# A change to a kernel

A Trainium2 kernel in raw Bass. Each change is traced through the code before it is run; then its result is given, and at the end why.

## The inputs

From the reference program:

~~~python
kernel_name = 'mk_perceiver_d1_seqx_r8_d3f6a2'
~~~

The reference program's inputs, by name, type and shape:

~~~text
x: float32 [1, 128, 512]
ctx_4096: float32 [1, 2048, 512]
mask_BxSxS2_ff0: float32 [1, 128, 2048]
L0_xattn_wq: float32 [512, 4096]
L0_xattn_wk: float32 [512, 1024]
L0_xattn_wv: float32 [512, 1024]
L0_xattn_wo: float32 [4096, 512]
L0_attn_in_proj_w: float32 [18560, 512]
L0_attn_conv_w: float32 [10240, 1, 4]
L0_attn_conv_b: float32 [10240]
L0_attn_dt_bias: float32 [128]
L0_attn_A_log: float32 [128]
L0_attn_D: float32 [128]
L0_attn_norm_weight: float32 [8192]
L0_attn_out_proj_w: float32 [512, 8192]
L0_ffn_weight_quantized: int32 [131072]
L0_ffn_weight_scales: float32 [512, 32]
L0_ffn_weight_zero_points: int32 [512, 32]
L0_ffn_bias: float32 [512]
~~~

## The kernel

This version passes the check below. Parts that the changes do not touch are left out, as marked.

~~~python
from contextlib import ExitStack
import numpy as np
import concourse.bass as bass
from concourse import mybir
F32 = mybir.dt.float32
F32R = mybir.dt.float32r
F16 = mybir.dt.float16
I32 = mybir.dt.int32
ALU = mybir.AluOpType
ACT = mybir.ActivationFunctionType
X_AXIS = mybir.AxisListType.X
P = 128
DM = 512
KC = DM // P
SK = 2048
KB = SK // 512
KT = SK // P
G = 8
HG = 4
# ... lines 20 to 22 left out
HC = 8
PH = 64
NS = 128
MH = 128
TAPS = 4
BCC = 4
XT_TILES = INTER // P + 4 * BCC
NG = 8
QG = 32
PAIRS = (slice(0, KC // 2), slice(KC // 2, KC))
HALF_STEPS = KT // 2
HALVES = (slice(0, DM // 2), slice(DM // 2, DM))
EPS = 1e-5
HALF_SCALE = 2.0 ** 15
# ... lines 37 to 42 stand in the diff
def keep_wait_apart(eng):
    eng.nop(nofuse=True)
def build(nc, x, mask, ctx_t, rope_k_cos, rope_k_sin, rope_q_cos, rope_q_sin, wk, wv, wq, wo, w_dt, w_bc,
          w_hs, w_gate, w_out, conv_w, conv_b, dt_bias, a_log, d_skip, norm_w, q_packed, q_scale, q_zero,
          q_bias, out):
    with ExitStack() as whole:
        def sb(name, shape, dt=F32, scope=whole):
            return scope.enter_context(nc.sbuf_tensor(name, shape, dt))
        xres = sb("xres", [P, DM])
        for_q = ExitStack()
        qx_lo = sb("qx_lo", [P, KC, P], F32R, for_q)
        qx_hi = sb("qx_hi", [P, KC, P], F32R, for_q)
        for_q.close()
        xn = sb("xn", [P, DM])
# ... lines 57 to 99 left out
        wqo_hi = sb("wqo_hi", [P, KC, 512], F32R, attn)
# ... lines 101 to 105 left out
        wqo_raw = sb("wqo_raw", [P, KC, 512], F32, arriving)
# ... lines 107 to 109 left out
        wqo_lo = sb("wqo_lo", [P, KC, 512], F32R, attn)
# ... lines 111 to 124 left out
        attn_hi = sb("attn_hi", [P, HG, P], F32R, output)
        attn_lo = sb("attn_lo", [P, HG, P], F32R, output)
# ... lines 127 to 202 left out
        bank = [whole.enter_context(nc.psum_tensor(f"bank{i}", [P, 512], F32)) for i in range(8)]
        ring_a = bank[0:4]
        ring_b = bank[4:6]
        pv_bank, oq_bank = bank[6], bank[7]
        last_pv_bank = [pv_bank, ring_a[1]]
# ... lines 208 to 211 left out
        head_out_bank = [ring_a[0], ring_a[1], pv_bank, oq_bank]
# ... lines 213 to 227 left out
        names = """consts_ready rounded_ready mask_in bias_in wk_in wv_in
            wq_in wo_in out_stored xres_half_added norm_stats norm_agg norm_eps norm_rstd xn_ready xnT_mm xnT_ready
            qx_hi_ready qx_lo_ready first_wq_hi first_wq_lo wq_hi_ready wq_lo_ready wo_hi_ready wo_lo_ready
            attn_hi_ready attn_lo_ready ctx_hi_ready ctx_lo_ready wk_hi_ready wk_lo_ready wv_hi_ready wv_lo_ready
# ... lines 232 to 251 left out
        def _(sp):
# ... lines 253 to 256 left out
            def load_rope_k(b):
                blk = slice(b * 512, (b + 1) * 512)
                sp.dma_start(cos_k[:, blk], rope_k_cos[:, blk]).then_inc(rope_k_in[b], 16)
                sp.dma_start(sin_k[:, blk], rope_k_sin[:, blk]).then_inc(rope_k_in[b], 16)
            for i, two in enumerate(PAIRS):
                sp.dma_start(ctx_raw[:, 0, two, :], ctx_t[:, two, 0:512]).then_inc(first_ctx_in[i], 16)
            sp.dma_start(wqo_raw[:, :, :], wq[0]).then_inc(s["wq_in"], 16)
# ... lines 264 to 275 left out
            sp.dma_start(wqo_raw[:, :, :], wq[1]).then_inc(s["wq_in"], 16)
# ... lines 277 to 280 left out
            def turn_low(g, h):
                sp.wait_ge(s["low_half_ready"], HG * g + h + 1)
                keep_wait_apart(sp)
                sp.dma_start_transpose(halves[:, h, 1, :].rearrange("p (t q) -> p t q", q=P), halves[:, h, 0, :])\
                    .then_inc(turned_low[h % 2], 16)
            def turn_high(g, h):
                sp.wait_ge(turned_low[h % 2], 32 * g + 16 * (h // 2 + 1))
                keep_wait_apart(sp)
                sp.dma_start_transpose(halves[:, h, 0, :].rearrange("p (t q) -> p t q", q=P), high_half[h])\
                    .then_inc(s["turned_high"], 16)
            def reload_mask(g):
                sp.wait_ge(s["turned_high"], 16 * HG * (g + 1))
                sp.dma_start(mask_sb[:, :], mask).then_inc(s["mask_in"], 16)
# ... lines 294 to 320 stand in the diff
                sp.dma_start(decay[:, slot, :, :].rearrange("p h l -> p (h l)"),
                             decay_rows[c, :].partition_broadcast(P)).then_inc(decay_in[slot], 16)
            sp.wait_ge(s["vproj_ready"], KB * G)
            sp.dma_start(packed[:, :, :], q_packed).then_inc(s["dequant_in"], 16)
            sp.dma_start(scale_sb[:, :, :], q_scale).then_inc(s["dequant_in"], 16)
            sp.dma_start(zero_sb[:, :, :], q_zero).then_inc(s["dequant_in"], 16)
            for i in range(2):
                sp.dma_start(w_gate_sb[:, i, :, :], w_bc[i]).then_inc(gate_in[i], 16)
            sp.dma_start(w_dt_sb[:, :, :], w_dt).then_inc(s["small_in"], 16)
            for dst, src in ((dtb_bc, dt_bias), (alog_bc, a_log), (d_bc, d_skip)):
                sp.dma_start(dst[:, :], src.partition_broadcast(P)).then_inc(s["small_in"], 16)
            sp.dma_start(cw[:, :, :], conv_w).then_inc(s["small_in"], 16)
            sp.dma_start(cb[:, :], conv_b).then_inc(s["small_in"], 16)
# ... lines 334 to 339 left out
            sp.wait_ge(s["scores_ready"], HG * KB * G)
# ... lines 341 to 378 left out
            for i, cols in enumerate(HALVES):
                sp.wait_ge(s["ffn_added"], i + 1)
                sp.dma_start(out[:, cols], xres[:, cols]).then_inc(s["out_stored"], 16)
            sp.wait_ge(s["out_stored"], 32)
        @block.tensor
        def _(pe):
# ... lines 385 to 414 left out
            def project_q(g):
                if first_head(g):
                    pe.wait_ge(s["qx_lo_ready"], 1)
                for c in range(KC):
# ... lines 419 to 422 left out
                    last = pairs(oq_bank[:, :], qx_hi[:, c, :], qx_lo[:, c, :], wqo_hi[:, c, :], wqo_lo[:, c, :],
# ... lines 424 to 433 left out
            def project_qk_and_first_v(g):
# ... lines 435 to 440 left out
                project_v_block(g, 0)
            def project_v_block(g, b):
                if b == 0:
                    pe.wait_ge(s["wv_lo_ready"], g + 1)
                if not first_head(g):
                    pe.wait_ge(s["krope_mul"], KB * g + b + 1)
                elif b == 2:
                    pe.wait_ge(s["krope_mul"], 1)
                elif b == 3:
                    pe.wait_ge(s["v_copied"], 1)
                dst = first_v_bank[b] if first_head(g) else ring_a[b]
                for c in range(KC):
                    last = pairs(dst[:, :], wv_hi[:, c, :], wv_lo[:, c, :],
                                 ctx_hi[:, c, b * 512:(b + 1) * 512], ctx_lo[:, c, b * 512:(b + 1) * 512],
                                 c == 0, c == KC - 1)
                last.then_inc(s["vproj_ready"], 1)
            def transpose_v_block(g, b):
                pe.wait_ge(s["v_copied"], KB * g + b + 1)
                if b == 0:
                    pe.wait_ge(s["qT_lo_ready"], g + 1)
                if b >= 2:
                    pe.wait_ge(s["v_lo_ready"], KB * g + b - 1)
                for t in range(4):
                    dst = ring_b[b % 2][:, t * P:(t + 1) * P]
                    if first_head(g):
                        last = pe.transpose(dst, first_v[b][:, t * P:(t + 1) * P], ident[:, :])
                    else:
                        last = pe.transpose(dst.bitcast(F32R), rope_b_r[:, b % 2, t * P:(t + 1) * P], ident_r[:, :])
                last.then_inc(s["vT_mm"], 1)
# ... lines 470 to 476 left out
                                pe.wait_ge(s["xres_ready"], HG * g + 16 - HG + b + 1)
                            pe.wait_ge(s["k_lo_ready"], KB * g + b + 1)
                            pe.wait_ge(s["v_copied"], KB * g + b + 1)
                        else:
                            pe.wait_ge(s["scores_masked"], HG * KB * g + j - KB + 1)
                        pairs(ring_a[b][:, :], qT_hi[:, h, :], qT_lo[:, h, :], k_hi[:, b * 512:(b + 1) * 512],
                              k_lo[:, b * 512:(b + 1) * 512], True, True).then_inc(s["scores_ready"], 1)
                    if h == 0:
                        transpose_v_block(g, KB - 1)
            def spread_inverse_sums(hi, lo):
                pe.matmul(oq_bank[:, :].rearrange("p (h t) -> p h t", h=HG), ones_r[:, :], hi, start=True, stop=False)
                pe.matmul(oq_bank[:, :].rearrange("p (h t) -> p h t", h=HG), ones_r[:, :], lo, start=False, stop=True)\
                    .then_inc(s["bcast_mm"], 1)
# ... lines 490 to 501 stand in the diff
                    pe.wait_ge(s["probs_ready"], HG * (G - 1) + 2)
                    pe.wait_ge(s["v_lo_ready"], KB * G)
                elif u == HALF_STEPS:
                    pe.wait_ge(s["probs_ready"], HG * G - 1)
                    pe.wait_ge(s["last_exp"], KB)
                if u >= 2:
                    pe.wait_ge(s["pt_lo_ready"], KT * (G - 1) + u - 1)
                for j in range(4):
                    last = pe.transpose(ring_b[(u + 1) % 2][:, j * P:(j + 1) * P].bitcast(F32R),
                                        probs_r[:, 2 * pair + j % 2, (tile + j // 2) * P:(tile + j // 2 + 1) * P],
                                        ident_r[:, :])
                last.then_inc(s["pT_mm"], 1)
            def last_values(u):
                pair, step = u // HALF_STEPS, u % HALF_STEPS
                pe.wait_ge(s["pt_lo_ready"], KT * (G - 1) + u + 1)
                for j in range(2):
                    tile, cols = 2 * step + j, HALVES[j]
                    last = pairs(last_pv_bank[pair][:, 0:DM // 2], v_hi[:, tile, :], v_lo[:, tile, :],
                                 pt_hi[u % 3][:, cols], pt_lo[u % 3][:, cols], tile == 0, tile == KT - 1)
                if step == HALF_STEPS - 1:
# ... lines 522 to 528 stand in the diff
                if pair == 1:
                    last.then_inc(s["half_mm"], 1)
            def attend_last():
                for u in range(KT):
                    if u == 2:
                        pe.wait_ge(s["scores_masked"], HG * KB * G - KB + 1)
                        turn_identity(16, ring_a[0])
                    last_transpose(u)
                    if u == LAST_SPREAD:
                        pe.wait_ge(s["rounded_ready"], 1)
                        pe.wait_ge(s["diag_ready"], 1)
                        spread_inverse_sums(last_diag_hi, last_diag_lo)
                    if u >= 2:
                        last_values(u - 2)
                last_values(KT - 2)
                pe.wait_ge(s["wo_lo_ready"], G)
                last_project_out(0, 0)
                last_values(KT - 1)
                last_project_out(0, 1)
                turn_identity(6, ring_a[2])
                last_project_out(1, 0)
# ... lines 550 to 558 stand in the diff
            pe.wait_ge(s["rounded_ready"], 2)
            transpose_norm(1)
            turn_identity(14, bank[4])
            project_k_block(0, 0)
            project_q(0)
            project_k_block(0, 1)
            project_v_block(0, 0)
            transpose_q(0)
            project_k_block(0, 2)
            project_v_block(0, 1)
            project_v_block(0, 2)
            transpose_v_block(0, 0)
            project_k_block(0, 3)
            transpose_v_block(0, 1)
            project_v_block(0, 3)
            transpose_v_block(0, 2)
            with pe.Fori(0, G - 1) as g:
# ... lines 576 to 583 stand in the diff
            scores(G - 1)
            attend_last()
            transpose_norm(2)
            turn_identity(6, bank[4])
            pe.wait_ge(s["xnT_ready"], 1)
            pe.wait_ge(s["small_in"], 112)
            for c in range(KC):
                last = pe.matmul(dt_bank[:, 0:MH], xnT[:, c, :], w_dt_sb[:, c, :], start=c == 0, stop=c == KC - 1)
            last.then_inc(s["dt_mm"], 1)
            def project_transposed(dst, w, done):
                for t in range(4):
                    for c in range(KC):
                        last = pe.matmul(dst[:, t * P:(t + 1) * P], w[:, c, t * P:(t + 1) * P], xnT[:, c, :],
                                         start=c == 0, stop=c == KC - 1)
# ... lines 598 to 621 left out
            def last_out(i, half):
                n = CH // 2 - 1
                hi, lo = ((y_gT_hi, y_gT_lo), (y_last_hi, y_last_lo))[i]
                dst, cols = (bank[6], bank[0])[half], HALVES[half]
# ... lines 626 to 628 left out
                for t in range(4):
                    pe.wait_ge(s["ygT_lo_ready"], 4 * (2 * n + i) + t + 1)
                    last = pairs(dst[:, 0:DM // 2], hi[:, t, :], lo[:, t, :], w_out_hi[:, i, t, cols],
                                 w_out_lo[:, i, t, cols], i == 0 and t == 0, i == 1 and t == 3)
# ... lines 633 to 712 left out
            for g in range(G):
# ... lines 714 to 734 left out
            transpose_norm(3)
            for dst, cols in zip((bank[5], bank[0]), HALVES):
                for c in range(KC):
                    pe.wait_ge(s["xnT_ready"], 2 + c // 2)
                    pe.wait_ge(s["wT_ready"], c + 1)
                    last = pe.matmul(dst[:, 0:DM // 2], xnT[:, c, :], wT[:, c, cols], start=c == 0, stop=c == KC - 1)
                last.then_inc(s["ffn_mm"], 1)
        @block.scalar
        def _(act):
            def wq_high(g):
                act.wait_ge(s["wq_in"], 16 * (g + 1))
                act.activation(wqo_hi[:, :, :], wqo_raw[:, :, :], ACT.Copy).then_inc(s["wq_hi_ready"], 1)
            def wo_high(g):
                act.wait_ge(s["wo_in"], 16 * (g + 1))
# ... lines 749 to 756 stand in the diff
                    .then_inc(s["qT_hi_ready"], 1)
            def k_high(g, b):
                act.wait_ge(s["krope_add"], KB * g + b + 1)
                act.activation(k_hi[:, b * 512:(b + 1) * 512], rope_a[:, (b + 1) % 2, :], ACT.Copy)\
                    .then_inc(s["k_hi_ready"], 1)
            def q_and_k_high(g):
                k_high(g, 0)
                q_high(g)
                k_high(g, 1)
                wo_high(g - 1)
                k_high(g, 2)
                k_high(g, 3)
            def exps_and_halves(g):
                for h in range(HG):
                    act.wait_ge(s["neg_max_ready"], HG * g + h + 1)
                    act.activation(probs[:, h, :], probs[:, h, :], ACT.Exp, bias=neg_max[:, h:h + 1],
                                   accum_out=row_sum[:, h:h + 1]).then_inc(s["probs_ready"], 1)
                    act.wait_ge(s["probs_ready"], HG * g + h + 1)
                    if h == 2:
                        act.wait_ge(s["scores_masked"], HG * KB * (g + 1))
                    act.activation(high_half[h], probs[:, h, :], ACT.Copy, scale=HALF_SCALE)\
                        .then_inc(s["high_half_ready"], 1)
            def turned_high_parts(g):
                for t in range(KT):
                    if t == 0:
                        act.wait_ge(s["turned_high"], 16 * HG * (g + 1))
                    if t == 2:
                        act.wait_ge(s["k_lo_ready"], KB * (g + 2))
                    if t >= 3:
# ... lines 786 to 791 stand in the diff
                            .then_inc(s["inverse_ready"], 1)
                v_copy(g + 1, 1)
            def v_copy(g, b):
                act.wait_ge(s["vproj_ready"], KB * g + max(b, 2 * (b % 2)) + 1)
                act.wait_ge(s["krope_add"], KB * g + KB)
                if b == 1:
                    act.wait_ge(s["pv_step"], KT * g - 1)
                if b >= 2:
                    act.wait_ge(s["vT_mm"], KB * g + b - 1)
                act.activation(rope_b[:, b % 2, :], ring_a[b][:, :], ACT.Copy).then_inc(s["v_copied"], 1)
            def v_high(g, b):
                act.wait_ge(s["vT_mm"], KB * g + b + 1)
                act.activation(v_hi[:, 4 * b:4 * b + 4, :].rearrange("p t d -> p (t d)"), ring_b[b % 2][:, :],
                               ACT.Copy).then_inc(s["v_hi_ready"], 1)
            def v_rest(g):
# ... lines 807 to 813 stand in the diff
                h, blk = HG - 1, slice(b * 512, (b + 1) * 512)
                act.activation(probs[:, h, blk], probs[:, h, blk], ACT.Exp, bias=neg_max[:, h:h + 1],
                               accum_out=block_max[:, h, b:b + 1]).then_inc(s["last_exp"], 1)
            def last_exps():
                for h in range(HG - 1):
                    act.wait_ge(s["neg_max_ready"], HG * (G - 1) + h + 1)
                    act.activation(probs[:, h, :], probs[:, h, :], ACT.Exp, bias=neg_max[:, h:h + 1],
                                   accum_out=row_sum[:, h:h + 1]).then_inc(s["probs_ready"], 1)
            def last_attn_high(pair):
                act.wait_ge(s["attn_out_ready"], pair + 1)
                act.activation(attn_hi[:, 2 * pair:2 * pair + 2, :].rearrange("p h t -> p (h t)"),
                               probs[:, 1, 256 * pair:256 * (pair + 1)], ACT.Copy).then_inc(s["attn_hi_ready"], 1)
            def last_pt_high():
                for u in range(KT):
                    if u == 2:
                        act.wait_ge(s["k_lo_ready"], KB * G)
                    if u % 2 == 1 and u // 2 < KB:
                        if u == 1:
                            act.wait_ge(s["neg_max_ready"], HG * G)
                        last_exp_block(u // 2)
                    act.wait_ge(s["pT_mm"], u + 1)
                    act.activation(pt_hi[u % 3], ring_b[(u + 1) % 2][:, :], ACT.Copy).then_inc(s["pt_hi_ready"], 1)
                    if u == LAST_SPREAD:
                        act.wait_ge(s["bcast_mm"], 1)
                        act.activation(probs[:, 2, 0:512], oq_bank[:, :], ACT.Copy).then_inc(s["bcast_ready"], 1)
                    if u == KT - 2:
                        last_attn_high(0)
            def ctx_high(b, pieces=slice(0, KC)):
                act.activation(ctx_hi[:, pieces, b * 512:(b + 1) * 512], ctx_raw[:, b, pieces, :], ACT.Copy)\
# ... lines 843 to 846 left out
            act.activation(qx_hi[:, :, :].rearrange("p c t -> p (c t)"), oq_bank[:, :], ACT.Copy)\
# ... lines 848 to 851 left out
            for two, done in zip(PAIRS, (s["first_wq_hi"], s["wq_hi_ready"])):
                act.activation(wqo_hi[:, two, :], wqo_raw[:, two, :], ACT.Copy).then_inc(done, 1)
# ... lines 854 to 856 left out
            def first_v_copy(b):
                act.wait_ge(s["vproj_ready"], b + 1)
                act.wait_ge(s["ctx_lo_ready"], 2 * b + 2)
                act.activation(first_v[b], first_v_bank[b][:, :], ACT.Copy).then_inc(s["v_copied"], 1)
# ... lines 861 to 871 left out
            v_high(0, 0)
            k_high(0, 2)
            v_high(0, 1)
# ... lines 875 to 877 left out
            act.activation(rope_b[:, 1, :], first_v_bank[KB - 1][:, :], ACT.Copy).then_inc(s["v_copied"], 1)
            v_high(0, 2)
            with act.Fori(0, G - 1) as g:
                v_high(g, KB - 1)
# ... lines 882 to 887 left out
            v_high(G - 1, KB - 1)
# ... lines 889 to 892 left out
            act.activation(xnT[:, :, :].rearrange("p c t -> p (c t)"), oq_bank[:, :], ACT.Copy)\
                .then_inc(s["xnT_ready"], 1)
            act.wait_ge(s["xnT_ready"], 1)
            act.activation(xnT_hi[:, :, :], xnT[:, :, :], ACT.Copy).then_inc(s["xnT_hi_ready"], 1)
            act.wait_ge(s["small_in"], 112)
            act.activation(alog_bc[:, :], alog_bc[:, :], ACT.Exp).then_inc(s["neg_a"], 1)
            act.activation(same_step_bank[:, :].rearrange("p (h l) -> p h l", h=4),
                           ident[:, :].unsqueeze(1).broadcast_to([P, 4, P]), ACT.Copy).then_inc(s["same_step_ready"], 1)
# ... lines 901 to 904 left out
            for i in range(BCC):
# ... lines 906 to 914 left out
                if i == 2:
                    act.wait_ge(gate_in[0], 32)
                    act.activation(w_gate_hi[:, :, :], w_gate_sb[:, 0, :, :], ACT.Copy)\
# ... lines 918 to 923 left out
            def gate_high(n, i):
                act.wait_ge(gate_in[i], 16 * n + 32)
                act.activation(w_gate_hi[:, :, :], w_gate_sb[:, i, :, :], ACT.Copy).then_inc(s["gate_hi_ready"], 1)
            def out_high(n, i):
# ... lines 928 to 932 left out
                act.activation(w_out_hi[:, i, :, :], w_out_sb[:, i, :, :], ACT.Copy).then_inc(s["wout_hi_ready"], 1)
# ... lines 934 to 990 left out
            act.activation(squares[:, :], hs_bank(0, 1)[:, :], ACT.Copy).then_inc(s["second_hs_copied"], 1)
# ... lines 992 to 1000 left out
            def wT_copy(c):
                act.wait_ge(s["wT_mm"], c + 1)
                act.activation(wT[:, c, :], bank[1 + c][:, :], ACT.Copy).then_inc(s["wT_ready"], 1)
            for c in range(KC - 1):
                wT_copy(c)
            for half, cols in enumerate(HALVES):
                act.wait_ge(s["xnT_mm"], 3 + half)
                act.activation(xnT[:, PAIRS[half], :].rearrange("p c t -> p (c t)"),
                               (oq_bank, bank[6])[half][:, cols], ACT.Copy).then_inc(s["xnT_ready"], 1)
            wT_copy(KC - 1)
        @block.vector
        def _(dve):
            def half_stats(n, half):
                if n > 1:
                    dve.wait_ge(s["xres_half_added"], 2 * (n - 2) + half + 1)
                dve.bn_stats(stats[:, half, :], xres[:, HALVES[half]]).then_inc(s["norm_stats"], 1)
            def layer_norm(n, meanwhile=None):
# ... lines 1018 to 1022 left out
                dve.tensor_scalar(xn[:, :], xres[:, :], mean_var[:, 0:1], rstd[:, 0:1], ALU.subtract, ALU.mult)\
                    .then_inc(s["xn_ready"], 1)
            def k_rotate(g, b):
                blk, slot = slice(b * 512, (b + 1) * 512), (b + 1) % 2
# ... lines 1027 to 1041 left out
            def q_rotate(g):
                dve.wait_ge(s["qproj_ready"], g + 1)
                q = oq_bank[:, :].rearrange("p (h two d) -> p h two d", h=HG, two=2)
                qb = rope_b[:, 0, :].rearrange("p (h two d) -> p h two d", h=HG, two=2)
# ... lines 1046 to 1052 left out
                dve.tensor_tensor(rope_a[:, 0, :], rope_a[:, 0, :], rope_b[:, 0, :], ALU.add)\
                    .then_inc(s["qrope_add"], 1)
            def q_low(g):
                dve.wait_ge(s["qT_hi_ready"], g + 1)
                dve.tensor_tensor(qT_lo[:, :, :].rearrange("p h t -> p (h t)"), ring_b[0][:, :],
                                  qT_hi[:, :, :].rearrange("p h t -> p (h t)").bitcast(F32), ALU.subtract)\
                    .then_inc(s["qT_lo_ready"], 1)
            def low_half(g, h):
                dve.wait_ge(s["high_half_ready"], HG * g + h + 1)
                dve.scalar_tensor_tensor(halves[:, h, 0, :], probs[:, h, :], HALF_SCALE, high_half[h], ALU.mult,
                                         ALU.subtract).then_inc(s["low_half_ready"], 1)
            def q_and_k(g):
                low_half(g - 1, 0)
                low_half(g - 1, 1)
# ... lines 1067 to 1074 stand in the diff
            def v_low(g, b):
                dve.wait_ge(s["v_hi_ready"], KB * g + b + 1)
                dve.tensor_tensor(v_lo[:, 4 * b:4 * b + 4, :].rearrange("p t d -> p (t d)"), ring_b[b % 2][:, :],
                                  v_hi[:, 4 * b:4 * b + 4, :].rearrange("p t d -> p (t d)").bitcast(F32),
                                  ALU.subtract).then_inc(s["v_lo_ready"], 1)
            def row_max(g, h):
                dve.wait_ge(s["scores_masked"], HG * KB * g + KB * (h + 1))
                dve.tensor_reduce(neg_max[:, h:h + 1], block_max[:, h, :], X_AXIS, ALU.max, negate=True)\
                    .then_inc(s["neg_max_ready"], 1)
            def mask_scores(g):
                for h in range(HG):
                    for b in range(KB):
                        dve.wait_ge(s["mask_in"], 16 * (g + 1))
                        dve.wait_ge(s["scores_ready"], HG * KB * g + KB * h + b + 1)
# ... lines 1089 to 1095 left out
                    if h == 0:
                        v_low(g, KB - 1)
                row_max(g, HG - 1)
            first_three, fourth = slice(0, HG - 1), slice(HG - 1, HG)
# ... lines 1100 to 1102 left out
            def last_split_inverse(heads, count):
# ... lines 1104 to 1106 left out
                dve.tensor_tensor(inv_lo[:, heads], inv_sum[:, heads], inv_hi[:, heads].bitcast(F32), ALU.subtract)\
# ... lines 1108 to 1112 left out
            def last_sums_step(t):
                if t == 2:
                    dve.wait_ge(s["probs_ready"], HG * G - 1)
                    last_invert(first_three, G)
# ... lines 1117 to 1123 left out
                if t == 8:
                    dve.wait_ge(s["last_exp"], KB)
                    dve.tensor_reduce(row_sum[:, fourth], block_max[:, HG - 1, :], X_AXIS, ALU.add)\
                        .then_inc(s["last_sum_ready"], 1)
                    dve.wait_ge(s["last_sum_ready"], 1)
                    last_invert(fourth, G + 1)
                if t == 9:
                    last_split_inverse(fourth, 2)
                if t == 10:
                    last_diagonal(last_diag_hi, fourth, inv_sum)
                    dve.wait_ge(s["inv_lo_ready"], 2)
                    last_diagonal(last_diag_lo, fourth, inv_lo).then_inc(s["diag_ready"], 1)
            def last_scale_out(pair):
                two = slice(256 * pair, 256 * (pair + 1))
                dve.wait_ge(s["bcast_ready"], 1)
                dve.wait_ge(s["pv_ready"], 1 + pair)
                dve.tensor_tensor(probs[:, 1, two], last_pv_bank[pair][:, 0:DM // 2], probs[:, 2, two], ALU.mult)\
# ... lines 1141 to 1147 stand in the diff
                    .then_inc(s["attn_lo_ready"], 1)
            def inverse_sums(g):
                dve.wait_ge(s["probs_ready"], HG * (g + 1))
                if not (isinstance(g, int) and g == 0):
                    dve.wait_ge(s["qT_mm"], g + 2)
                dve.reciprocal(inv_sum, row_sum[:, :]).then_inc(s["inv_sum_ready"], 1)
            def turned_low_parts(g):
                for t in range(KT):
                    if t == 0:
                        for low in turned_low:
                            dve.wait_ge(low, 32 * (g + 1))
                        dve.wait_ge(s["turned_high"], 16 * HG * (g + 1))
                    if t >= 3:
                        dve.wait_ge(s["pv_step"], KT * g + t - 2)
                    dve.tensor_copy(pt_lo[t % 3].rearrange("p (h q) -> p h q", h=HG), halves[:, :, 1, t * P:(t + 1) * P])\
# ... lines 1163 to 1168 stand in the diff
                    dve.tensor_tensor(pt_lo[t % 3], ring_b[(t + 1) % 2][:, :], pt_hi[t % 3].bitcast(F32), ALU.subtract)\
                        .then_inc(s["pt_lo_ready"], 1)
                    last_sums_step(t)
                    if t == KT - 3:
                        last_scale_out(0)
                    if t == KT - 2:
                        last_attn_low(0)
            def add_head(g, h):
                dve.wait_ge(s["oproj_ready"], HG * g + h + 1)
                dve.wait_ge(s["xres_ready"], 16 + HG * g + h)
# ... lines 1179 to 1188 stand in the diff
            layer_norm(1)
            def ctx_low(b, i, pieces=slice(0, KC)):
                dve.wait_ge(s["ctx_hi_ready"], i)
                dve.tensor_tensor(ctx_lo[:, pieces, b * 512:(b + 1) * 512], ctx_raw[:, b, pieces, :],
                                  ctx_hi[:, pieces, b * 512:(b + 1) * 512].bitcast(F32), ALU.subtract)\
                    .then_inc(s["ctx_lo_ready"], 1)
            def first_k_rotate(b):
                dve.wait_ge(rope_k_in[b], 64 if b == 0 else 32)
                k_rotate(0, b)
            ctx_low(0, 1, PAIRS[0])
            dve.wait_ge(s["qx_hi_ready"], 1)
            dve.tensor_tensor(qx_lo[:, :, :].rearrange("p c t -> p (c t)"), oq_bank[:, :],
                              qx_hi[:, :, :].rearrange("p c t -> p (c t)").bitcast(F32), ALU.subtract)\
                .then_inc(s["qx_lo_ready"], 1)
            ctx_low(0, 2, PAIRS[1])
            for two, high, low in zip(PAIRS, ("first_wq_hi", "wq_hi_ready"), ("first_wq_lo", "wq_lo_ready")):
                dve.wait_ge(s[high], 1)
                dve.tensor_tensor(wqo_lo[:, two, :], wqo_raw[:, two, :], wqo_hi[:, two, :].bitcast(F32), ALU.subtract)\
# ... lines 1207 to 1210 left out
            q_rotate(0)
            ctx_low(2, 5, PAIRS[0])
            ctx_low(2, 6, PAIRS[1])
            first_k_rotate(0)
            q_low(0)
            first_k_rotate(1)
            ctx_low(3, 7)
            first_k_rotate(2)
            v_low(0, 0)
            first_k_rotate(3)
            v_low(0, 1)
            v_low(0, 2)
            with dve.Fori(0, G - 1) as g:
                mask_scores(g)
# ... lines 1225 to 1233 stand in the diff
                v_low(g + 1, 2)
            def low_digits():
                dve.wait_ge(s["dequant_in"], 48)
                dve.tensor_scalar(digits[:, :, :, 0], packed[:, :, :], 15, None, ALU.bitwise_and)\
                    .then_inc(s["digits_ready"], 1)
            def high_digits():
                dve.tensor_scalar(digits[:, :, :, 1], packed[:, :, :], 4, None, ALU.arith_shift_right)\
                    .then_inc(s["digits_ready"], 1)
            def subtract_zeros(rows):
                dve.wait_ge(s["digits_ready"], 2)
                for o in rows:
                    dve.tensor_tensor(levels[:, o, :].rearrange("p (g k) -> p g k", g=QG),
                                      digits[:, o, :, :].rearrange("p (g k) two -> p g (k two)", g=QG),
                                      zero_sb[:, o, :].unsqueeze(2).broadcast_to([P, QG, DM // QG]), ALU.subtract)\
                        .then_inc(s["digits_off"], 1)
            mask_scores(G - 1)
# ... lines 1250 to 1252 left out
            for half, src in enumerate((oq_bank, bank[0])):
                cols = HALVES[half]
                dve.wait_ge(s["half_mm"], half + 1)
                dve.tensor_tensor(xres[:, cols], xres[:, cols], src[:, 0:DM // 2], ALU.add)\
# ... lines 1257 to 1268 left out
            dve.tensor_tensor(xnT_lo[:, :, :], xnT[:, :, :], xnT_hi[:, :, :].bitcast(F32), ALU.subtract)\
# ... lines 1270 to 1323 left out
            def ygT_low(n, i, last_chunk=False):
                c = 2 * n + i
                for t in range(4):
# ... lines 1327 to 1329 left out
                    dve.scalar_tensor_tensor(lo[:, t, :], ygT_bank(t, c)[:, t * P:(t + 1) * P],
                                             nw[:, bass.ds(4 * c + t, 1)], hi[:, t, :].bitcast(F32),
                                             ALU.mult, ALU.subtract).then_inc(s["ygT_lo_ready"], 1)
# ... lines 1333 to 1414 left out
            for half, src in enumerate((bank[6], bank[0])):
                cols = HALVES[half]
                dve.wait_ge(s["half_mm"], half + 3)
                dve.scalar_tensor_tensor(xres[:, cols], src[:, 0:DM // 2], group_scale[:, 0:1], xres[:, cols],
# ... lines 1419 to 1423 left out
            dve.tensor_scalar(xn[:, :], xres[:, :], mean_var[:, 0:1], None, ALU.subtract).then_inc(s["xn_ready"], 1)
# ... lines 1425 to 1429 left out
            for half, src in enumerate((bank[5], bank[0])):
                cols = HALVES[half]
                dve.wait_ge(s["ffn_mm"], half + 1)
                dve.scalar_tensor_tensor(xres[:, cols], src[:, 0:DM // 2], rstd[:, 0:1], xres[:, cols], ALU.mult,
                                         ALU.add).then_inc(s["ffn_added"], 1)
        @block.gpsimd
        def _(pool):
            def norm_scale(n):
                pool.wait_ge(s["norm_agg"], n)
                pool.tensor_scalar(var_eps[:, :], mean_var[:, 1:2], EPS, None, ALU.add).then_inc(s["norm_eps"], 1)
                pool.wait_ge(s["norm_eps"], n)
                pool.tensor_tensor(rstd[:, :], var_eps[:, :], half_neg[:, :], ALU.pow).then_inc(s["norm_rstd"], 1)
            def split_weight(raw, hi, lo, arrived, hi_done, lo_done, g):
                pool.wait_ge(arrived, 16 * (g + 1))
                keep_wait_apart(pool)
                pool.tensor_copy(hi[:, :, :], raw[:, :, :]).then_inc(hi_done, 1)
# ... lines 1446 to 1453 stand in the diff
                                       ALU.subtract)\
                        .then_inc(s["k_lo_ready"], 1)
            def split_wk(g):
                split_weight(wk_raw, wk_hi, wk_lo, s["wk_in"], s["wk_hi_ready"], s["wk_lo_ready"], g)
            def split_wv(g):
                split_weight(wv_raw, wv_hi, wv_lo, s["wv_in"], s["wv_hi_ready"], s["wv_lo_ready"], g)
            def wqo_low(hi_ready, done, g):
# ... lines 1461 to 1466 stand in the diff
            pool.tensor_copy(ones_r[:, :], ones[:, :]).then_inc(s["rounded_ready"], 1)
            pool.affine_select(out=ident[:, :], in_=ones[:, :], compare_op=ALU.is_equal, fill=0.0, base=0,
                               pattern=[[-1, P]], channel_multiplier=1).then_inc(s["consts_ready"], 1)
            pool.wait_ge(s["consts_ready"], 3)
            pool.tensor_copy(ident_r[:, :], ident[:, :]).then_inc(s["rounded_ready"], 1)
            norm_scale(1)
            split_wk(0)
            split_wv(0)
            k_low(0)
            with pool.Fori(1, G) as g:
# ... lines 1477 to 1484 stand in the diff
                pool.wait_ge(s["wout_hi_ready"], 2 * n + i + 1)
                pool.tensor_tensor(w_out_lo[:, i, :, :], w_out_sb[:, i, :, :], w_out_hi[:, i, :, :].bitcast(F32),
                                   ALU.subtract).then_inc(s["wout_lo_ready"], 1)
            def gate_low(n, i):
                pool.wait_ge(s["gate_hi_ready"], 2 * n + i + 1)
                pool.tensor_tensor(w_gate_lo[:, i, :, :], w_gate_sb[:, i, :, :], w_gate_hi[:, :, :].bitcast(F32),
                                   ALU.subtract).then_inc(s["gate_lo_ready"], 1)
            def last_gate_low():
                pool.wait_ge(s["gate_hi_ready"], CH)
                for two in PAIRS:
                    pool.tensor_tensor(w_gate_lo[:, 1, two, :], w_gate_sb[:, 1, two, :],
                                       w_gate_hi[:, two, :].bitcast(F32), ALU.subtract).then_inc(s["last_gate_lo"], 1)
            def group_norm(n):
# ... lines 1498 to 1509 left out
            pool.tensor_tensor(w_gate_lo[:, 0, :, :], w_gate_sb[:, 0, :, :], w_gate_hi[:, :, :].bitcast(F32),
                               ALU.subtract).then_inc(s["first_gate_lo"], 1)
# ... lines 1512 to 1554 left out
def kernel(**inputs):
# ... lines 1556 to 1561 left out
    gate_end, hs_end, bc_end = INTER, 2 * INTER, 2 * INTER + 2 * G * NS
    k_cos, k_sin, q_cos, q_sin = _rope_tables()
    laid = {
# ... lines 1565 to 1571 left out
        "wo": a["L0_xattn_wo"].reshape(G, HG, DH, DM).transpose(0, 2, 1, 3),
# ... lines 1573 to 1597 left out
~~~

## The check

Each version is built for the chip and then run in the instruction-level simulator with its race detector on. The run must end, and the outputs must be finite and agree with the reference within bounds. A version can fail by a data race, a semaphore race, a deadlock, NaN or inf, wrong values, a read of memory that it has not written, or a refusal by the build. The simulator fills memory that was never written with NaN and refuses most reads of bytes that still belong to an earlier tile. The race detector takes semaphore waits and drains, with what follows from them, as order. Queue order serves between TensorE's matmuls and transposes, except in the row-tile case below; on another engine it does not order a compute instruction's write after an earlier compute instruction's read, whatever the distance. It also counts as data races, when nothing orders them, two engines on one PSUM bank and 32-partition quadrant, reads included; two matmuls from different row tiles of one tiling mode into one bank and quadrant; and two Pool instructions in which different Q7 cores both read or both write the same 16 partitions, the cores being counted from each operand's start partition. A wait on an engine's compute instruction covers its earlier compute instructions. Most reads of SBUF or PSUM bytes last written under another tensor's name are refused, padding included.

## Change 1, to the kernel above

~~~diff
--- before.py
+++ after.py
@@ -37,6 +37,7 @@
 LOWEST = -3.4028234663852886e38
 SUM_STEPS = (1, 3)
 LAST_SPREAD = 12
+VALUE_TURN = 6
 def at_least(eng, sem, count):
     if not isinstance(count, int) or count > 0:
         eng.wait_ge(sem, count)
@@ -294,27 +295,28 @@
             def turn_first_heads(g):
                 turn_low(g, 0)
                 turn_low(g, 1)
+                turn_high(g, 0)
+                turn_high(g, 1)
                 sp.wait_ge(s["qproj_ready"], g + 2)
                 sp.dma_start(wqo_raw[:, :, :], wo[g]).then_inc(s["wo_in"], 16)
-                turn_high(g, 0)
-                turn_high(g, 1)
+            def turn_last_heads(g):
                 turn_low(g, 2)
+                turn_low(g, 3)
                 turn_high(g, 2)
-            def turn_last_head(g):
-                turn_low(g, 3)
                 turn_high(g, 3)
-                reload_mask(g)
             with sp.Fori(2, G) as g:
                 turn_first_heads(g - 2)
+                turn_last_heads(g - 2)
                 sp.wait_ge(s["kproj_ready"], KB * g)
                 sp.dma_start(wk_raw[:, :, :], wk[g]).then_inc(s["wk_in"], 16)
-                turn_last_head(g - 2)
+                reload_mask(g - 2)
                 sp.wait_ge(s["vproj_ready"], KB * g)
                 sp.dma_start(wv_raw[:, :, :], wv[g]).then_inc(s["wv_in"], 16)
                 sp.wait_ge(s["oproj_ready"], HG * (g - 1))
                 sp.dma_start(wqo_raw[:, :, :], wq[g]).then_inc(s["wq_in"], 16)
             turn_first_heads(G - 2)
-            turn_last_head(G - 2)
+            turn_last_heads(G - 2)
+            reload_mask(G - 2)
             sp.wait_ge(s["oproj_ready"], HG * (G - 1))
             sp.dma_start(wqo_raw[:, :, :], wo[G - 1]).then_inc(s["wo_in"], 16)
             def load_decay(c, slot):
@@ -490,12 +492,15 @@
             def attend(g):
                 project_v_block(g + 1, 1)
                 project_v_block(g + 1, 2)
+                project_v_block(g + 1, 3)
                 pe.wait_ge(s["v_lo_ready"], KB * (g + 1))
                 for t in range(KT):
                     pe.wait_ge(s["pt_hi_ready"], KT * g + t + 1)
                     pe.wait_ge(s["pt_lo_ready"], KT * g + t + 1)
                     pairs(pv_bank[:, :], v_hi[:, t, :], v_lo[:, t, :], pt_hi[t % 3], pt_lo[t % 3], t == 0, t == KT - 1)\
                         .then_inc(s["pv_step"], 1)
+                    if t == VALUE_TURN:
+                        transpose_v_block(g + 1, 0)
             def last_transpose(u):
                 pair, tile = u // HALF_STEPS, 2 * (u % HALF_STEPS)
                 if u == 0:
@@ -522,7 +527,7 @@
                     last.then_inc(s["pv_ready"], 1)
             def last_project_out(pair, half):
                 dst, cols = (oq_bank, bank[0])[half], HALVES[half]
-                pe.wait_ge(s["attn_lo_ready"], G + pair)
+                pe.wait_ge(s["attn_lo_ready"], 2 * (G - 1) + pair + 1)
                 for h in (2 * pair, 2 * pair + 1):
                     last = pairs(dst[:, 0:DM // 2], attn_hi[:, h, :], attn_lo[:, h, :], wqo_hi[:, h, cols],
                                  wqo_lo[:, h, cols], h == 0, h == HG - 1)
@@ -550,9 +555,9 @@
                 last_project_out(1, 1)
             def project_out(g):
                 pe.wait_ge(s["wo_lo_ready"], g + 1)
-                pe.wait_ge(s["attn_lo_ready"], g + 1)
                 pe.wait_ge(s["inverse_ready"], g + 1)
                 for h in range(HG):
+                    pe.wait_ge(s["attn_lo_ready"], 2 * g + h // 2 + 1)
                     pairs(head_out_bank[h][:, :], attn_hi[:, h, :], attn_lo[:, h, :], wqo_hi[:, h, :],
                           wqo_lo[:, h, :], True, True).then_inc(s["oproj_ready"], 1)
             pe.wait_ge(s["consts_ready"], 3)
@@ -576,8 +581,6 @@
                 scores(g)
                 project_qk_and_first_v(g + 1)
                 attend(g)
-                transpose_v_block(g + 1, 0)
-                project_v_block(g + 1, 3)
                 transpose_v_block(g + 1, 1)
                 project_out(g)
                 transpose_v_block(g + 1, 2)
@@ -749,8 +752,9 @@
                 act.activation(wqo_hi[:, :, :], wqo_raw[:, :, :], ACT.Copy).then_inc(s["wo_hi_ready"], 1)
             def attn_high(g):
                 act.wait_ge(s["pv_step"], KT * (g + 1))
-                act.activation(attn_hi[:, :, :].rearrange("p h t -> p (h t)"), pv_bank[:, :], ACT.Copy)\
-                    .then_inc(s["attn_hi_ready"], 1)
+                for pair, cols in enumerate(HALVES):
+                    act.activation(attn_hi[:, 2 * pair:2 * pair + 2, :].rearrange("p h t -> p (h t)"),
+                                   pv_bank[:, cols], ACT.Copy).then_inc(s["attn_hi_ready"], 1)
             def q_high(g):
                 act.wait_ge(s["qT_mm"], g + 1)
                 act.activation(qT_hi[:, :, :].rearrange("p h t -> p (h t)"), ring_b[0][:, :], ACT.Copy)\
@@ -786,6 +790,8 @@
                         act.wait_ge(s["pv_step"], KT * g + t - 2)
                     act.activation(pt_hi[t % 3].rearrange("p (h q) -> p h q", h=HG), halves[:, :, 0, t * P:(t + 1) * P],
                                    ACT.Copy).then_inc(s["pt_hi_ready"], 1)
+                    if t == VALUE_TURN + 2:
+                        v_high(g + 1, 0)
                     if t == SUM_STEPS[1]:
                         act.wait_ge(s["inv_sum_ready"], g + 1)
                         act.activation(inverse[:, :], inv_sum, ACT.Copy, scale=1.0 / HALF_SCALE)\
@@ -807,7 +813,8 @@
                 for b in range(KB - 1):
                     if b == 0:
                         attn_high(g - 1)
-                    v_high(g, b)
+                    else:
+                        v_high(g, b)
                     if b + 2 < KB:
                         v_copy(g, b + 2)
             def last_exp_block(b):
@@ -1067,8 +1074,8 @@
                 k_rotate(g, 0)
                 q_rotate(g)
                 low_half(g - 1, 2)
+                low_half(g - 1, 3)
                 k_rotate(g, 1)
-                low_half(g - 1, 3)
                 k_rotate(g, 2)
                 q_low(g)
                 k_rotate(g, 3)
@@ -1141,7 +1148,7 @@
                     .then_inc(s["attn_out_ready"], 1)
             def last_attn_low(pair):
                 two = slice(2 * pair, 2 * pair + 2)
-                dve.wait_ge(s["attn_hi_ready"], G + pair)
+                dve.wait_ge(s["attn_hi_ready"], 2 * (G - 1) + pair + 1)
                 dve.tensor_tensor(attn_lo[:, two, :].rearrange("p h t -> p (h t)"),
                                   probs[:, 1, 256 * pair:256 * (pair + 1)],
                                   attn_hi[:, two, :].rearrange("p h t -> p (h t)").bitcast(F32), ALU.subtract)\
@@ -1163,6 +1170,8 @@
                         .then_inc(s["pt_lo_ready"], 1)
                     if t == SUM_STEPS[0]:
                         inverse_sums(g)
+                    if t == VALUE_TURN + 4:
+                        v_low(g + 1, 0)
             def last_pt_low():
                 for t in range(KT):
                     dve.wait_ge(s["pt_hi_ready"], KT * (G - 1) + t + 1)
@@ -1179,10 +1188,12 @@
                 dve.scalar_tensor_tensor(xres[:, :], head_out_bank[h][:, :], inverse[:, h:h + 1], xres[:, :], ALU.mult,
                                          ALU.add).then_inc(s["xres_ready"], 1)
             def attn_low(g):
-                dve.wait_ge(s["attn_hi_ready"], g + 1)
-                dve.tensor_tensor(attn_lo[:, :, :].rearrange("p h t -> p (h t)"), pv_bank[:, :],
-                                  attn_hi[:, :, :].rearrange("p h t -> p (h t)").bitcast(F32), ALU.subtract)\
-                    .then_inc(s["attn_lo_ready"], 1)
+                for pair, cols in enumerate(HALVES):
+                    two = slice(2 * pair, 2 * pair + 2)
+                    dve.wait_ge(s["attn_hi_ready"], 2 * g + pair + 1)
+                    dve.tensor_tensor(attn_lo[:, two, :].rearrange("p h t -> p (h t)"), pv_bank[:, cols],
+                                      attn_hi[:, two, :].rearrange("p h t -> p (h t)").bitcast(F32), ALU.subtract)\
+                        .then_inc(s["attn_lo_ready"], 1)
             dve.wait_ge(s["xres_ready"], 16)
             half_stats(1, 0)
             half_stats(1, 1)
@@ -1225,9 +1236,8 @@
                 q_and_k(g + 1)
                 turned_low_parts(g)
                 attn_low(g)
-                v_low(g + 1, 0)
+                v_low(g + 1, 1)
                 add_head(g, 0)
-                v_low(g + 1, 1)
                 add_head(g, 1)
                 add_head(g, 2)
                 add_head(g, 3)
@@ -1446,8 +1456,8 @@
                 pool.wait_ge(hi_done, g + 1)
                 pool.tensor_tensor(lo[:, :, :], raw[:, :, :], hi[:, :, :].bitcast(F32), ALU.subtract)\
                     .then_inc(lo_done, 1)
-            def k_low(g):
-                for b in range(KB):
+            def k_low(g, blocks=range(KB)):
+                for b in blocks:
                     blk = slice(b * 512, (b + 1) * 512)
                     pool.wait_ge(s["k_hi_ready"], KB * g + b + 1)
                     pool.tensor_tensor(k_lo[:, blk], rope_a[:, (b + 1) % 2, :], k_hi[:, blk].bitcast(F32),
@@ -1461,6 +1471,14 @@
                 pool.wait_ge(hi_ready, g + 1)
                 pool.tensor_tensor(wqo_lo[:, :, :], wqo_raw[:, :, :], wqo_hi[:, :, :].bitcast(F32), ALU.subtract)\
                     .then_inc(done, 1)
+            def wo_low_quarters(g, quarters):
+                for h in quarters:
+                    if h == 0:
+                        pool.wait_ge(s["wo_hi_ready"], g + 1)
+                    last = pool.tensor_tensor(wqo_lo[:, h, :], wqo_raw[:, h, :], wqo_hi[:, h, :].bitcast(F32),
+                                              ALU.subtract)
+                    if h == HG - 1:
+                        last.then_inc(s["wo_lo_ready"], 1)
             pool.memset(half_neg[:, :], -0.5).then_inc(s["consts_ready"], 1)
             pool.memset(ones[:, :], 1.0).then_inc(s["consts_ready"], 1)
             pool.wait_ge(s["consts_ready"], 2)
@@ -1477,8 +1495,10 @@
                 split_wk(g)
                 wqo_low(s["wq_hi_ready"], s["wq_lo_ready"], g)
                 split_wv(g)
-                k_low(g)
-                wqo_low(s["wo_hi_ready"], s["wo_lo_ready"], g - 1)
+                k_low(g, range(2))
+                wo_low_quarters(g - 1, range(2))
+                k_low(g, range(2, KB))
+                wo_low_quarters(g - 1, range(2, HG))
             split_weight(wqo_raw, wqo_hi, wqo_lo, s["wo_in"], s["wo_hi_ready"], s["wo_lo_ready"], G - 1)
             norm_scale(2)
             def out_low(n, i):
~~~

### Trace

1. Hunks in order.
- `VALUE_TURN = 6`: new constant.
- SP: `turn_high(g, 0/1)` move ahead of the `wo` load. Heads 2 and 3 become low, low, high, high. `reload_mask` moves after the `wk` load. Touches `halves`, `turned_low`, `turned_high`, `mask_in`, `wo_in`.
- PE `attend`: `project_v_block(g + 1, 3)` moves up (`ring_a[3]`); `transpose_v_block(g + 1, 0)` moves into step t == 6 (`ring_b[0]`, `vT_mm`).
- `last_project_out`, `project_out`: new `attn_lo_ready` counts, two per head group.
- ACT `attn_high`: two half-bank copies of `pv_bank`. `turned_high_parts`: `v_high(g + 1, 0)` at t == 8. `v_rest` drops it.
- DVE: `low_half(g - 1, 3)` before `k_rotate(g, 1)`; `v_low(g + 1, 0)` at t == 10; `attn_low` in two halves; `v_low(g + 1, 1)` before `add_head(g, 0)`.
- Pool: `k_low` in two parts, with `wo_low_quarters` between and after.

2. SP order: can the earlier `turn_high` block the `wo` load for ever? `turn_high(g, 0)` waits `turned_low[0]` at 32g + 16, met by `turn_low(g, 0)`, which needs `low_half_ready` 4g + 1. DVE does `low_half(g - 1, 0)` and then `(1)` first in `q_and_k`, and ACT's halves come from `exps_and_halves`, which depend on no `wo` of the same group. For heads 2 and 3, `turned_low[0]` and `[1]` each reach 32g + 32 from one more transfer apiece. The waits see full multiples of 16 per semaphore. All transposes stay on SP's single stream. `turned_high` is waited only at 64(g + 1). The sequence ends.

3. Does `low_half(g - 1, 3)` before `k_rotate(g, 1)` starve anything? It needs `high_half_ready` for head 3, which ACT produces in `exps_and_halves(g)`, where only `scores_masked`, earlier DVE work and ACT's own `probs_ready` are waited for. `reload_mask` still waits `turned_high` at 64(g + 1) before it writes `mask_sb`. SP's wait for `kproj_ready` KB*g in between is met by PE's projection for g - 1, which needs nothing from the mask of the next group. Closed by that wait.

4. `project_v_block(g + 1, 3)` earlier: its destination `ring_a[3]` held the k projection. The block waits `krope_mul` at KB*(g+1) + 4, so DVE has used k block 3. `vproj_ready` now reaches KB*(g+1) + 4 sooner; `v_copy` for b = 3 waits exactly that value. `head_out_bank` is `ring_a[0]`, `ring_a[1]`, `pv_bank`, `oq_bank`, so `project_out` does not overwrite bank 3 before its copy.

5. `transpose_v_block(g + 1, 0)` at t == 6, g = 0: waits `v_copied` 5 and `qT_lo_ready` 2, then writes `ring_b[0]`. The q transpose in that bank has been read by `q_high` and `q_low` when `qT_lo_ready` is 2. `v_copy(g + 1, 0)` is called in omitted lines; its exact place is not printed. `turned_high_parts` ends with `v_copy(g + 1, 1)`, so count 5 has to come from a call before that one.

6. `v_high(1, 0)` at ACT's t == 8 waits `vT_mm` 5 and writes `v_hi` tiles 0 to 3. PE read those tiles for g = 0 at t = 0 to 3, before the transposes of t == 6; PE matmuls complete in program order, so `vT_mm` covers those reads. At t = 8 ACT has waited `pv_step` 6 and published `pt_hi_ready` 9, so PE can pass t = 6 and the transpose. `v_low(1, 0)` at DVE's t = 10 waits `v_hi_ready` 5, which follows, and writes `v_lo` tiles 0 to 3. Reads of `ring_b[0]` by ACT and then DVE are ordered by `v_hi_ready`. No cycle appears here: DVE's t = 10 needs `pv_step` 8, which does not depend on `v_lo` block 0.

7. `attn_high` with `attn_low`. Before, one ACT copy of `pv_bank` incremented `attn_hi_ready`, and DVE's only read of the bank waited for it. After, with g = 0, ACT runs:
`act.activation(attn_hi[:, 2 * pair:2 * pair + 2, :]..., pv_bank[:, cols], ACT.Copy).then_inc(s["attn_hi_ready"], 1)` for pair 0, then pair 1.
DVE runs `dve.wait_ge(s["attn_hi_ready"], 2 * g + pair + 1)`, so 1 for pair 0, then `tensor_tensor(..., pv_bank[:, cols], ...)`.
Does anything order ACT's pair 1 read against DVE's pair 0 read? The value 1 is reached when ACT's first copy completes, while the second copy, reading columns 256 to 511, is next on ACT with no wait in front. DVE's pair 0 subtraction reads columns 0 to 255. ACT waits for nothing from DVE between its copies, and DVE waits for nothing of ACT's pair 1 until its own second instruction, at value 2.

8. Are those the same bank and quadrant? `pv_bank` is `bank[6]`, `[P, 512]` F32: 2 KiB per partition, one whole bank on 128 partitions. Both halves lie in it. The PSUM page of the Trainium skill says that ScalarE reading together with VectorE on one bank and quadrant collides even at disjoint columns, and that the guard has to be by bank, not by address. The check counts reads. So ACT's pair 1 read and DVE's pair 0 read are an unordered pair, in every loop trip from g = 0 on.

9. Could the pair be separated by something else? ACT's order after the pair 0 copy is the pair 1 copy itself; `pv_step` was waited once, before both. DVE's preceding work is `turned_low_parts`, whose last wait is `pv_step` at 13 within the group; it implies nothing about ACT's second copy. Nothing printed closes it.

10. Remaining counts. `project_out` waits `attn_lo_ready` 2g + 1 for h = 0, 1 and 2g + 2 for h = 2, 3; h = 2 writes `pv_bank` only after both DVE halves, each after its ACT half. PE's overwrite is therefore ordered. The loop leaves 2(G - 1) = 14, and the last group's waits `2 * (G - 1) + pair + 1` are 15 and 16 on both semaphores. These agree.

11. Pool: `wo_low_quarters(g - 1, range(2))` waits `wo_hi_ready` g. ACT runs `wo_high` after `k_high(g, 1)`, which needs DVE's rotation and not Pool's later blocks. `k_low` blocks 2 and 3 follow; `k_lo_ready` keeps its four increments in order. `wo_lo_ready` comes on the last quarter, on an engine instruction of the same queue after the others. All operands are in SBUF.

12. `v_low(g + 1, 1)` before `add_head(g, 0)` waits `v_hi_ready` KB*(g+1) + 2, from PE's block 1 transpose, issued ahead of `project_out`. No loop back to `add_head` is visible there.

13. Weighing: the moved v work, the SP reorder and the Pool split are ordered by the waits quoted, with one omitted `v_copy` call taken as unseen. The split of the `pv_bank` evacuation leaves ACT's second half reading the bank while DVE may read the first half, on all schedules unordered. The forecast is a data race on a PSUM bank, in `attn_high` against `attn_low`, at g = 0.

Verdict before the run: it fails with a data race (chance of passing: 4 in 100).

### Result

The version failed with a data race.

~~~text
PsumBankConflict: PSUM bank conflict (core 0): DVE READ(bank6) and the earlier Activation READ(bank6) both use PSUM bank 6, partitions 0-31, and nothing orders them: the earlier instruction is Activation instruction #60 and engine DVE is only synchronized with Activation instructions through #59.
Prior Instruction I-2107 : ACT Activation out=[dt.float32r@attn_hi_set+256:[[512, 128], [1, 256]]] in=[dt.float32@bank6_set+256:[[512, 128], [1, 256]], 0, 1, 0] func=ActivationFunctionType.Copy  update:S[attn_hi_ready]++1
Current Instruction I-2849 : DVE TensorTensor wait:S[attn_hi_ready]>=R[DVE_tmp_2846] out=[dt.float32r@attn_lo_set:[[512, 128], [1, 256]]] in=[dt.float32@bank6_set:[[512, 128], [1, 256]], dt.float32@attn_hi_set:[[512, 128], [1, 256]]] op=AluOpType.subtract  update:S[attn_lo_ready]++1
~~~

## Trying a fix

Steps 7 and 8 found it: Activation #60 is the `bank6_set+256` read of `attn_high`; the DVE read of `bank6_set` is synchronized only through #59. DVE's first half must wait for both copies, count `2 * g + 2`; the half-bank split and staged `attn_lo_ready` can stay.

~~~diff
--- before.py
+++ after.py
@@ -1191,5 +1191,5 @@
                 for pair, cols in enumerate(HALVES):
                     two = slice(2 * pair, 2 * pair + 2)
-                    dve.wait_ge(s["attn_hi_ready"], 2 * g + pair + 1)
+                    dve.wait_ge(s["attn_hi_ready"], 2 * g + 2)
                     dve.tensor_tensor(attn_lo[:, two, :].rearrange("p h t -> p (h t)"), pv_bank[:, cols],
                                       attn_hi[:, two, :].rearrange("p h t -> p (h t)").bitcast(F32), ALU.subtract)\
~~~

Both ACT reads of `pv_bank` now complete before either DVE read. ACT issues its second copy without waiting for DVE, so no cycle arises, and each group still adds two to both semaphores. `project_out` writes `pv_bank` only at h = 2, after the second subtraction. The remaining risk is a fault this one hid, in the moved value turns, the SP order or left-out lines such as the `v_copy` call; the counts traced so far hold. Chance of passing: 87 in 100.

The patched version passed the check.

The pass confirms that waiting for both copies removes the bank conflict and that no second fault was hidden behind it in the check; the patched version was not run on a chip. The patch cures the fault. It gives up only the overlap of DVE's first subtraction with ACT's second copy, the very overlap that was unsafe. The half-bank copies and the staged `attn_lo_ready` waits in `project_out` stay.

## Why change 1 failed

The deciding rule is in the check's text and on the PSUM page of the Trainium skill: ScalarE and VectorE may not be in one bank and 32-partition quadrant at once, reads and disjoint columns included. Before the change, one whole-bank copy in `attn_high` and the wait `g + 1` in `attn_low` put DVE's subtraction after ACT's only read in the group.

The fault is real on a chip when the two reads overlap: the page reports `PSUM_COLLISION` for ScalarE-read with VectorE-read, with mostly wrong data for colliding readers. This kernel on a chip: not run.

The trace in hindsight. The forecast was right, by the right cause, and steps 7 and 8 decided it. Three side statements are false, and none touches the verdict. Step 1 says that `reload_mask` moves after the `wk` load, but in the loop it already stood after that load, inside `turn_last_head`; what moves is the turning of head 3, now ahead of the load. Step 3 names `exps_and_halves(g)` as the source for `low_half(g - 1, 3)`, but the count waited for, `HG * (g - 1) + 4` on `high_half_ready`, comes from `exps_and_halves(g - 1)`. Step 7 calls the subtraction "DVE's only read of the bank", but `add_head(g, 2)` also reads `pv_bank`, as `head_out_bank[2]`, after `oproj_ready`. Step 5 rested on the left-out `v_copy(g + 1, 0)` call. The patched version keeps the SP reorder, the moved v work and the Pool split, so its pass settles those doubts for the check; nothing is settled for a chip.

To carry over. When one engine's PSUM evacuation is split into column pieces with a semaphore increment per piece, check that the engine released by the first piece does not read or write the same bank and quadrant while the later pieces are still outstanding.
